# A change to a kernel

A Trainium2 kernel in raw Bass. Each change is traced through the code before it is run; then its result is given, and at the end why.

## The inputs

From the reference program:

~~~python
kernel_name = 'mk_vit_tower_cls_d1_tok_img768_r4_8ad60f'
~~~

The reference program's inputs, by name, type and shape:

~~~text
x: float32 [64, 3, 224, 224]
cls_tok: float32 [1, 1, 192]
L0_tok_W: float32 [192, 768]
L0_tok_b: float32 [192]
L0_attn_W_in: float32 [192, 768]
L0_attn_conv_w: float32 [4, 384, 384]
L0_attn_conv_b: float32 [384]
L0_attn_W_x: float32 [384, 32]
L0_attn_W_dt: float32 [384, 384]
L0_attn_b_dt: float32 [384]
L0_attn_A_log: float32 [384, 16]
L0_attn_D: float32 [384]
L0_attn_W_out: float32 [384, 192]
L0_attn_gamma: float32 [192]
L0_attn_beta: float32 [192]
L0_ffn_switch_w: float32 [192, 8]
L0_ffn_switch_b: float32 [8]
L0_ffn_w1: float32 [8, 192, 768]
L0_ffn_b1: float32 [8, 768]
L0_ffn_w2: float32 [8, 768, 192]
L0_ffn_b2: float32 [8, 192]
~~~

## The kernel

This version passes the check below. Parts that the changes do not touch are left out, as marked.

~~~python
from contextlib import ExitStack
import concourse.bass as bass
from concourse import mybir
F32 = mybir.dt.float32
I32 = mybir.dt.int32
BF16 = mybir.dt.bfloat16
U32 = mybir.dt.uint32
ALU = mybir.AluOpType
ACT = mybir.ActivationFunctionType
AX = mybir.AxisListType
ds = bass.ds
P = 128
# ... lines 13 to 15 left out
L = PATCHES + 1
TOK = IMAGES * L
N2 = 2 * L
# ... lines 19 to 25 left out
MB = INNER // P
NS = 16
# ... lines 28 to 43 left out
SP = 4
NG = NS // SP
NQ = P // 32
UNITS = MB * NG
BUFS = 4
REP = 16 * SP
DDU = 16 * MB * NQ
# ... lines 51 to 56 left out
def need(eng, sem, count):
    if not isinstance(count, int) or count > 0:
        eng.wait_ge(sem, count)
def build(nc, x, cls_tok, tok_w, tok_b, w_inx, w_zlo, w_zhi, conv_w, conv_b, w_x, w_dt, b_dt, a_log, d_skip, w_out, gamma,
# ... lines 61 to 64 left out
    ddu_dram = nc.dram_tensor("delta_du_scratch", (2, MB, 32, 2, NQ, N2), F32, kind="Internal").ap()
    with ExitStack() as ctx:
        def sb(name, shape, dt=F32):
            return ctx.enter_context(nc.sbuf_tensor(name, shape, dt))
        def sem(name):
            return ctx.enter_context(nc.semaphore(name))
# ... lines 71 to 77 left out
        pick = sb("pick", [P, 2 * NG, P], BF16)
# ... lines 79 to 84 left out
        neg_a = sb("neg_a", [P, UNITS * NQ])
# ... lines 86 to 95 left out
        def carve(parts, *shape):
            n = 1
            for k in shape:
                n *= k
            v = arena[0:parts, at[0]:at[0] + n]
            at[0] += n + n % 2
            if len(shape) == 2:
                v = v.rearrange("p (a b) -> p a b", a=shape[0])
            elif len(shape) == 3:
                v = v.rearrange("p (a b c) -> p a b c", a=shape[0], b=shape[1])
            elif len(shape) == 4:
                v = v.rearrange("p (a b c d) -> p a b c d", a=shape[0], b=shape[1], c=shape[2])
            return v
        patches = carve(P, KP, 2, L)
        h = [carve(H0, 4, DIM) for _ in range(2)]
        hn = carve(H0, 4, DIM)
        ob = carve(H0, 4, DIM)
        t_lo = carve(P, 2, L + 3)
        t_hi = carve(P, 2, L + 3)
        xz = [carve(P, 2 * MB, N2) for _ in range(2)]
        spv = carve(P, MB, N2)
        spe = carve(P, MB, N2)
        ddu = carve(P, MB, 2, N2)
# ... lines 119 to 125 stand in the diff
        hb = [carve(P, NQ, N2) for _ in range(BUFS)]
        rows = [carve(H0, 4, 2 * DIM) for _ in range(2)]
        h2_lo = carve(P, 4, H0)
        h2_hi = carve(P, 4, H0)
        st1, st2, st3 = (carve(H0, 4, 6) for _ in range(3))
        mv1, mv2, mv3 = (carve(H0, 4, 2) for _ in range(3))
        rs1, rs2, rs3 = (carve(H0, 4) for _ in range(3))
        nb1, nb2, nb3 = (carve(H0, 4) for _ in range(3))
        raw_taps = arena[:, hb_at:hb_at + TAPS * MB * INNER].rearrange("p (t k n) -> p t k n", t=TAPS, k=MB)
        raw_win = y.rearrange("p a b -> p (a b)")[:, 0:MB * DIM].rearrange("p (k n) -> p k n", k=MB)
        a_end = at[0]
        at[0] = 0
        ex = carve(H0, COLS, E)
        oh = carve(H0, E, COLS)
        member = carve(H0, E, COLS)
        place = carve(H0, E, COLS)
        sel = carve(H0, E, COLS)
# ... lines 143 to 155 left out
        before = carve(H0, H0)
# ... lines 157 to 162 left out
        lo_t, hi_t, mid_t, cnt, room = (carve(H0, E) for _ in range(5))
        lo_c, hi_c = carve(H0, E), carve(H0, E)
        gates = carve(H0, COLS, 2)
        tile_no = carve(1, TILES)
        tile_cmp = carve(1, TILES, E)
        tile_ex = carve(1, TILES).bitcast(I32)
        slot_id = carve(P, SC).bitcast(I32)
        sidx = [carve(H0, 8).bitcast(I32) for _ in range(2)]
        sval = [carve(H0, 8).bitcast(I32) for _ in range(2)]
        gidx = [carve(P, 2).bitcast(I32) for _ in range(GRING)]
        pidx = [carve(P, 2).bitcast(I32) for _ in range(2)]
        grow = [carve(P, 2, 2 * DIM) for _ in range(GRING)]
        ggate = [carve(P, 2, 2) for _ in range(GRING)]
        wp = [carve(P, W_HI + W_DOWN + KF) for _ in range(GRING)]
        b2r = [carve(P, DIM) for _ in range(GRING)]
        g_t = [carve(P, 2, TS) for _ in range(2)]
        hid = [carve(P, KF, TS) for _ in range(2)]
        mo = [carve(P, 2, DIM) for _ in range(2)]
        mt = [carve(P, 2, DIM) for _ in range(2)]
        assert max(a_end, at[0]) <= ARENA, (a_end, at[0])
# ... lines 183 to 189 stand in the diff
        ps_t = pb[7]
        ps_g = pb[3:5]
        ps_hid = (pb[0:2], pb[2:4])
        ps_last = pb[4:6]
        ps_out = pb[6]
        s_const = sem("consts_landed")
        s_taps = sem("raw_taps_landed")
        s_pool0 = sem("pool_consts_set")
        s_dve0 = sem("dve_consts_set")
        s_nega = sem("neg_a_ready")
        s_clsrow = sem("class_row_landed")
        s_pick = sem("pick_clear")
        s_vmm = sem("tap_product_done")
        s_vcopy = sem("tap_copied")
        s_patch = sem("patches_landed")
        s_tokmm = sem("tok_product_done")
        s_h = sem("h_ready")
        s_st1 = sem("stats1_ready")
        s_mv1 = sem("meanvar1_ready")
        s_rs1 = sem("rstd1_ready")
        s_hn = sem("hn_ready")
        s_trf = sem("front_transposed")
        s_trf_copied = sem("front_transposes_copied")
        s_gmm = sem("front_product_done")
        s_gev = sem("front_product_copied")
        s_x = sem("x_ready")
        s_z = sem("z_ready")
# ... lines 217 to 224 stand in the diff
        s_spc = sem("softplus_rest")
        s_spl = sem("softplus_ln")
        s_spd = sem("softplus_sum")
        s_delta = sem("delta_ready")
        s_du = sem("du_ready")
# ... lines 230 to 237 stand in the diff
        s_rep = [sem(f"delta_du_spread{m}") for m in range(MB)]
        s_oev = sem("out_product_copied")
        s_onorm = sem("out_normalised")
        s_ysum = sem("state_sum_done")
        s_yev = sem("y_ready")
        s_ysz = sem("y_gated")
        s_opmm = sem("out_product_done")
        s_st2 = sem("stats2_ready")
        s_mv2 = sem("meanvar2_ready")
        s_rs2 = sem("rstd2_ready")
        s_gam = sem("gamma_applied")
        s_hbeta = sem("residual_beta_ready")
        s_h2 = sem("h2_ready")
        s_st3 = sem("stats3_ready")
        s_mv3 = sem("meanvar3_ready")
        s_rs3 = sem("rstd3_ready")
# ... lines 254 to 291 left out
        OUT, TOKS, FT, CS, BT, ROUTE = 3, 9, 14, 16, 20, 22
        K_OF = (0, 1, 2, 5, 6, 7, 8, 11, 12, 13)
        def kbank(k, odd):
            return ps_k2[(k + odd) % 2]
# ... lines 296 to 302 left out
        def _(sp):
# ... lines 304 to 320 left out
            def store_rows(n, r):
                sp.wait_ge(s_rows, n + 1)
                t = rows_dram[ds(n * N2, N2), :].rearrange("(b t) d -> t b d", b=2)
# ... lines 324 to 326 left out
            def store_ddu(n, r):
                sp.wait_ge(s_du, n + 1)
                for m in range(MB):
                    for q in range(NQ):
# ... lines 331 to 333 left out
            def load_rep(n, r, m):
                need(sp, s_scan, 2 * UNITS * (n - 1) + 2 * NG * (m + 1))
                for j in range(SP):
                    sp.dma_start(rep[m][j * 32:(j + 1) * 32], ddu_dram[r, m]).then_inc(s_rep[m], 16)
            def body(i, r, front, tok):
# ... lines 339 to 341 left out
                if front:
# ... lines 343 to 390 left out
        @block.gpsimd
        def _(pool):
            pool.memset(ident[:, :], 0.0).then_inc(s_pool0, 1)
            for c, v in enumerate((-0.5, -1.0, EPS)):
                pool.memset(small[:, c, :], v).then_inc(s_pool0, 1)
            pool.wait_ge(s_pool0, 4)
            pool.affine_select(out=ident[:, :], in_=ident[:, :], compare_op=ALU.not_equal, fill=1.0, base=0,
                               pattern=[[-1, P]], channel_multiplier=1).then_inc(s_pool0, 1)
            def rstd(n, which):
                s_mv, mv, rs, nb, s_out, s_applied = ((s_mv1, mv1, rs1, nb1, s_rs1, s_hn), (s_mv2, mv2, rs2, nb2, s_rs2, s_onorm),
                                                      (s_mv3, mv3, rs3, nb3, s_rs3, s_rows))[which - 1]
                need(pool, s_applied, n)
                pool.wait_ge(s_mv, n + 1)
                pool.tensor_tensor(mv[:, :, 0], mv[:, :, 0], small[0:H0, 1, :], ALU.mult)
                pool.tensor_tensor(mv[:, :, 1], mv[:, :, 1], small[0:H0, 2, :], ALU.add).then_inc(s_var[which - 1], 1)
                pool.wait_ge(s_var[which - 1], n + 1)
# ... lines 407 to 418 stand in the diff
            def fill_rows(n, r):
                pool.wait_ge(s_h, 2 * (n + 1))
                need(pool, s_stored[r], 16 * (n - r))
                pool.tensor_tensor(rows[r][:, :, 0:DIM], h[r][:, :, :], bet[:, :].unsqueeze(1).to_broadcast([H0, 4, DIM]),
                                   ALU.add).then_inc(s_hbeta, 1)
            def gate_y(n, r, m):
                pool.wait_ge(s_yev, MB * n + m + 1)
                if m == 0:
                    pool.wait_ge(s_z, n + 1)
                pool.tensor_tensor(y[:, m, :], y[:, m, :], xz[r][:, MB + m, :], ALU.mult).then_inc(s_ysz, 1)
            def apply_gamma(n):
                pool.wait_ge(s_onorm, n + 1)
                pool.tensor_tensor(ob[:, :, :], ob[:, :, :], gam[:, :].unsqueeze(1).to_broadcast([H0, 4, DIM]),
                                   ALU.mult).then_inc(s_gam, 1)
            def add_residual(n, r):
                pool.wait_ge(s_gam, n + 1)
# ... lines 435 to 438 left out
                pool.tensor_tensor(spv[:, :, :], spv[:, :, :], spe[:, :, :], ALU.add).then_inc(s_spd, 1)
                pool.wait_ge(s_spd, n + 1)
                pool.wait_ge(s_spt, n + 1)
                pool.tensor_tensor(spv[:, :, :], spv[:, :, :], delta[:, :, :], ALU.subtract).then_inc(s_spc, 1)
            def make_delta(n, r):
                pool.wait_ge(s_spl, n + 1)
                pool.wait_ge(s_spc, n + 1)
                pool.tensor_tensor(delta[:, :, :], spv[:, :, :], du[:, :, :], ALU.add).then_inc(s_delta, 1)
                pool.wait_ge(s_delta, n + 1)
                pool.tensor_tensor(du[:, :, :], delta[:, :, :], xz[r][:, 0:MB, :], ALU.mult).then_inc(s_du, 1)
            def body(i, r, front, tokens):
                back = not isinstance(i, int) or i >= 1
                o = 1 - r
                n = i + 1
                for u in range(UNITS):
                    if back and u == 2:
# ... lines 455 to 464 stand in the diff
                        rest_bc(n, o)
                    if u == 6:
                        gate_y(i, r, 0)
                    if front and u == 7:
                        softplus_rest(n)
                        make_delta(n, o)
                    if tokens and u == 8:
                        rstd(i + 2, 1)
                    if back and u == 7:
                        apply_gamma(i - 1)
                        add_residual(i - 1, o)
                    if back and u == 10:
                        rstd(i - 1, 3)
                    if u == 10:
                        gate_y(i, r, 1)
            pool.wait_ge(s_pool0, POOL0)
            rstd(0, 1)
            rstd(1, 1)
# ... lines 483 to 488 stand in the diff
                body(i, 0, True, True)
                body(i + 1, 1, True, True)
# ... lines 491 to 497 stand in the diff
            add_residual(n, 1)
            rstd(n, 3)
            pool.wait_ge(s_stored[0], 16 * PAIRS)
            pool.wait_ge(s_stored[1], 16 * PAIRS)
            pool.wait_ge(s_lg, PAIRS)
            pool.memset(before, 1.0).then_inc(s_pool0, 1)
            pool.memset(every, 1.0).then_inc(s_pool0, 1)
            pool.memset(valid, 1.0).then_inc(s_pool0, 1)
            pool.memset(one_cols, 1.0).then_inc(s_pool0, 1)
            pool.iota(slot_id, [[0, SC]], base=NOBODY, channel_multiplier=0).then_inc(s_pool0, 1)
            pool.iota(ids.rearrange("p (b f) -> p b f", f=2), [[L, IMAGES], [HSTEP, 2]], base=0,
                      channel_multiplier=1).then_inc(s_pool0, 1)
            pool.iota(weights8, [[-1, E]], base=E, channel_multiplier=0,
                      allow_small_or_imprecise_dtypes=True).then_inc(s_pool0, 1)
            pool.iota(tile_no, [[1, TILES]], base=0, channel_multiplier=0,
                      allow_small_or_imprecise_dtypes=True).then_inc(s_pool0, 1)
# ... lines 514 to 567 left out
        def _(act):
# ... lines 569 to 571 left out
            act.activation(neg_a[:, :], neg_a[:, :], ACT.Copy, scale=-1.0).then_inc(s_nega, 1)
            def decays(n, k):
                m, g = k // (2 * NG), k // 2 % NG
                if k % (2 * NG) == 0:
                    act.wait_ge(s_rep[m], REP * (n + 1))
                need(act, s_scan, 2 * UNITS * n + k - 1)
                for f in range(2):
                    q = k % 2 * 2 + f
                    c = (m * NG + g) * NQ + q
                    d = rep[m][:, 0, q, :].rearrange("p (b t) -> p b t", b=2)[:, :, 1:L]
                    o = decay[k % 2][:, f * N2:(f + 1) * N2].rearrange("p (b t) -> p b t", b=2)[:, :, 1:L]
# ... lines 583 to 594 left out
            def copy_out(n, o, b):
                act.wait_ge(s_opmm, 2 * n + b + 1)
                if b == 0:
                    need(act, s_h2, n)
                act.activation(ob[:, 2 * b:2 * b + 2, :].rearrange("p f d -> p (f d)"), kbank(OUT + b, o)[0:H0, 0:2 * DIM],
                               ACT.Copy).then_inc(s_oev, 1)
            def out_norm(n, cs):
                normalise(n, lambda c: ob[:, c, :], lambda c: ob[:, c, :], rs2, nb2, s_rs2, s_onorm, cs)
            def row_norm(n, r):
                need(act, s_trb, 2 * (n - 1))
                normalise(n, lambda c: rows[r][:, c, DIM:2 * DIM], lambda c: rows[r][:, c, 0:DIM], rs3, nb3, s_rs3, s_rows,
                          range(4))
            def copy_front_t(n, o, b):
                act.wait_ge(s_trf, 2 * n + b + 1)
                if b == 0:
                    need(act, s_gmm, 10 * n)
                v = kbank(FT + b, o)
# ... lines 612 to 621 stand in the diff
                if t < BC:
                    if t == 0:
                        need(act, s_yev, MB * (n - 1))
# ... lines 625 to 632 stand in the diff
                elif t < Z:
                    m = t - DT
                    if m == 0:
                        need(act, s_delta, n)
                    act.activation(spv[:, m, :], src, ACT.Relu, bias=bdt[:, m:m + 1])
                    ins = act.activation(spe[:, m, :], src, ACT.Abs, bias=bdt[:, m:m + 1])
                else:
                    if t == Z:
                        need(act, s_ysz, MB * (n - 1))
                    ins = act.activation(xz[r][:, MB + t - Z, :], src, ACT.Copy)
                ins.then_inc(s_gev, 1)
            def middle_bc(n, r):
                act.wait_ge(s_bcrest, n + 1)
                act.activation(bc3[r][DLO:P], bcf[DLO:P], ACT.Copy).then_inc(s_bcmid, 1)
            def silu_x(n, r):
                act.wait_ge(s_gev, 10 * n + BC)
                act.activation(xz[r][:, 0:MB, :], xz[r][:, 0:MB, :], ACT.Silu).then_inc(s_x, 1)
# ... lines 650 to 659 left out
            def copy_back_t(n, o, b):
# ... lines 661 to 663 left out
                v = kbank(BT + b, o)
                act.activation(h2_lo[:, 2 * b:2 * b + 2, :], v[:, 0:2 * H0], ACT.Copy)
                act.activation(h2_hi[0:DLO, 2 * b:2 * b + 2, :], v[0:DLO, 2 * H0:4 * H0], ACT.Copy).then_inc(s_trb_copied, 1)
            def body(i, r, front, tokens):
                back = not isinstance(i, int) or i >= 1
                o = 1 - r
                n = i + 1
                for k in range(2 * UNITS):
                    decays(i, k)
                    if front:
# ... lines 674 to 679 left out
                        silu_z(i, r)
                    if back and k in (8, 9):
                        copy_out(i - 1, r, k - 8)
                    if front and k == 12:
                        middle_bc(n, o)
                    if back and k == 12:
                        out_norm(i - 1, (0, 1))
                    if front and k == 14:
                        softplus_exp(n)
                    if back and k == 14:
                        out_norm(i - 1, (2, 3))
                    if front and k == 15:
                        softplus_ln(n)
                    if tokens and k == 19:
                        front_norm(i + 2, r)
                    if tokens and k == 21:
# ... lines 696 to 708 stand in the diff
            act.wait_ge(s_dve0, CLEAR)
            front_norm(0, 0)
            copy_front_t(0, 0, 0)
            copy_front_t(0, 0, 1)
            for t in range(10):
                if t == BC:
                    silu_x(0, 0)
                copy_product(0, 0, t)
                if t == BC:
                    middle_bc(0, 0)
                if t == Z - 1:
# ... lines 720 to 726 stand in the diff
            for i in range(4):
                body(i, i % 2, True, True)
            with act.Fori(4, PAIRS - 3, 2) as i:
                body(i, 0, True, True)
                body(i + 1, 1, True, True)
            body(PAIRS - 2, 0, True, False)
            body(PAIRS - 1, 1, False, False)
            n = PAIRS - 1
            copy_out(n, 0, 0)
            copy_out(n, 0, 1)
            out_norm(n, range(4))
            row_norm(n, 1)
            copy_back_t(n, 0, 0)
            copy_back_t(n, 0, 1)
            act.wait_ge(s_exin, 1)
            act.activation(ex, ex, ACT.Exp).then_inc(s_exout, 1)
            def batch(t, r):
                need(act, s_scat[r], 16 * 8 * ((t - r) // 2) if isinstance(t, int) else 64 * (t - r))
                act.activation(sidx[r], desti[:, ds(t * 8, 8)], ACT.Copy)
                act.activation(sval[r], ids[:, ds(t * 8, 8)], ACT.Copy).then_inc(s_dest[r], 1)
# ... lines 747 to 752 left out
            def tile_copies(k, g):
                act.wait_ge(s_mtr, k + 1)
                need(act, s_m1, k - 1)
                act.activation(g_t[g % 2][:, 0, :], ps_t[:, 0:TS], ACT.Copy)
                act.activation(g_t[g % 2][0:DLO, 1, :], ps_t[0:DLO, TS:2 * TS], ACT.Copy)
                act.activation(g_t[g % 2][DLO:P, 1, :], ps_t[0:DLO, TS:2 * TS], ACT.Copy).then_inc(s_mtc, 1)
# ... lines 759 to 780 left out
        def _(pe):
# ... lines 782 to 792 left out
            def tok(n, o, b):
                if b == 0:
                    pe.wait_ge(s_patch, 16 * (n + 1))
                v = kbank(TOKS + b, o)
# ... lines 797 to 801 left out
            def front_t(n, o, b):
                pe.wait_ge(s_hn, n + 1)
                v = kbank(FT + b, o)
# ... lines 805 to 809 left out
            def conv(n, r, t):
                v = kbank(K_OF[t], 1 - r)
                c = slice(t * P, (t + 1) * P)
                pe.wait_ge(s_trf_copied, 2 * (n + 1))
                for k in range(TAPS):
                    pe.matmul(v[:, 0:N2], v_lo[:, k, c], t_lo[:, :, k:k + L], start=(k == 0), stop=False)
                for k in range(2):
                    mm = pe.matmul(v[:, 0:N2], v_hi[:, k, c], t_hi[:, :, 2 * k:2 * k + L], start=False, stop=(k == 1))
                mm.then_inc(s_gmm, 1)
            def bc(n, r):
                v = kbank(K_OF[BC], 1 - r)
                pe.wait_ge(s_x, n + 1)
                for k in range(MB):
                    mm = pe.matmul(v[:, 0:N2], wx[:, k].rearrange("p c n -> p (c n)"), xz[r][:, k, :], start=(k == 0),
                                   stop=(k == MB - 1))
                mm.then_inc(s_gmm, 1)
            def dt(n, r, t):
                v = kbank(K_OF[t], 1 - r)
                c = slice((t - DT) * P, (t - DT + 1) * P)
                for k in range(MB):
                    mm = pe.matmul(v[:, 0:N2], wdt[:, k, c], xz[r][:, k, :], start=(k == 0), stop=(k == MB - 1))
                mm.then_inc(s_gmm, 1)
            def z(n, r, t):
                v = kbank(K_OF[t], 1 - r)
# ... lines 834 to 852 stand in the diff
                mm.then_inc(s_ysum, 1)
            def out_product(n, o, b):
                if b == 0:
                    pe.wait_ge(s_ysz, MB * (n + 1))
                v = kbank(OUT + b, o)
                for f in range(2):
                    c = b * L + f * HSTEP
                    for k in range(MB):
                        mm = pe.matmul(v[0:H0, f * DIM:(f + 1) * DIM], y[:, k, c:c + H0], wout[:, k, :], start=(k == 0),
                                       stop=(k == MB - 1))
                mm.then_inc(s_opmm, 1)
            def back_t(n, r, o, b):
                pe.wait_ge(s_rows, n + 1)
                v = kbank(BT + b, o)
                for f in range(2):
                    src = rows[r][:, 2 * b + f, DIM:2 * DIM]
                    pe.transpose(v[:, f * H0:(f + 1) * H0], src[:, 0:P], ident[0:H0, 0:H0])
                    mm = pe.transpose(v[0:DLO, (2 + f) * H0:(3 + f) * H0], src[:, P:DIM], ident[0:H0, 0:H0])
                mm.then_inc(s_trb, 1)
            def router(n, o):
                pe.wait_ge(s_trb_copied, 2 * (n + 1))
                for c in range(4):
                    v = kbank(ROUTE, o)[0:H0, c * E:(c + 1) * E]
                    pe.matmul(v, h2_lo[:, c, :], sww_lo[:, :], start=True, stop=False)
                    mm = pe.matmul(v, h2_hi[:, c, :], sww_hi[:, :], start=False, stop=True)
                mm.then_inc(s_lgmm, 1)
            def body(i, r, front, tokens):
                back = not isinstance(i, int) or i >= 1
                o = 1 - r
# ... lines 882 to 896 stand in the diff
                        need(pe, s_lg, i - 1)
                        conv(n, o, 1)
                    if front and u == 2:
                        pe.wait_ge(s_gev, 10 * n + 1)
                        conv(n, o, 2)
                    if back and u == 3:
# ... lines 903 to 909 stand in the diff
                            pe.wait_ge(s_gev, 10 * n + 3)
                        out_product(i - 1, r, 1)
                    if front and u == 4:
                        need(pe, s_oev, 2 * i - 1)
                        bc(n, o)
                        need(pe, s_oev, 2 * i)
                        dt(n, o, DT)
                    if front and u == 5:
                        pe.wait_ge(s_gev, 10 * n + BC + 1)
                        dt(n, o, DT + 1)
                        pe.wait_ge(s_gev, 10 * n + DT + 1)
                        dt(n, o, DT + 2)
                    if tokens and u == 6:
                        pe.wait_ge(s_gev, 10 * n + DT + 2)
                        tok(i + 2, r, 0)
                    if tokens and u == 7:
                        pe.wait_ge(s_gev, 10 * n + DT + 3)
                        tok(i + 2, r, 1)
                    if front and u == 8:
                        if tokens:
                            pe.wait_ge(s_h, 2 * (i + 2) + 1)
                        else:
                            pe.wait_ge(s_gev, 10 * n + Z)
                        z(n, o, Z)
                        if tokens:
                            pe.wait_ge(s_h, 2 * (i + 3))
                        z(n, o, Z + 1)
                    if front and u == 9:
                        pe.wait_ge(s_gev, 10 * n + Z + 1)
                        z(n, o, Z + 2)
                    if tokens and u == 10:
                        pe.wait_ge(s_gev, 10 * n + Z + 2)
                        front_t(i + 2, r, 0)
                        pe.wait_ge(s_gev, 10 * n + Z + 3)
                        front_t(i + 2, r, 1)
                    if front and u == 10:
                        if tokens:
# ... lines 947 to 969 stand in the diff
            pe.wait_ge(s_pool0, POOL0)
            pe.wait_ge(s_dve0, CLEAR)
            pe.wait_ge(s_vcopy, VPROD)
            tok(0, 0, 0)
            tok(0, 0, 1)
            pe.wait_ge(s_h, 2)
            tok(1, 1, 0)
            tok(1, 1, 1)
            pe.wait_ge(s_h, 4)
            front_t(0, 0, 0)
            front_t(0, 0, 1)
            conv(0, 0, 0)
            conv(0, 0, 1)
            pe.wait_ge(s_gev, 1)
            conv(0, 0, 2)
            bc(0, 0)
            dt(0, 0, DT)
            pe.wait_ge(s_gev, BC + 1)
            dt(0, 0, DT + 1)
            pe.wait_ge(s_gev, DT + 1)
            dt(0, 0, DT + 2)
            pe.wait_ge(s_gev, DT + 2)
            z(0, 0, Z)
            pe.wait_ge(s_gev, DT + 3)
            z(0, 0, Z + 1)
# ... lines 995 to 1011 stand in the diff
                body(i, 0, True, True)
                body(i + 1, 1, True, True)
            body(PAIRS - 2, 0, True, False)
            body(PAIRS - 1, 1, False, False)
            n = PAIRS - 1
            state_sum(n, UNITS - 2)
            state_sum(n, UNITS - 1)
            pe.wait_ge(s_lg, n)
            out_product(n, 0, 0)
            out_product(n, 0, 1)
            pe.wait_ge(s_oev, 2 * PAIRS)
            back_t(n, 1, 0, 0)
            back_t(n, 1, 0, 1)
            router(n, 0)
            def rank(src):
                for half in range(2):
# ... lines 1028 to 1093 left out
        def _(dve):
# ... lines 1095 to 1114 left out
            dve.memset(pick[:, :, :], 0.0).then_inc(s_pick, 1)
            dve.wait_ge(s_pool0, POOL0)
            dve.wait_ge(s_pick, 1)
            for j in range(SP):
                v = slice(j * 32, (j + 1) * 32)
                if j in PIECES:
                    dve.tensor_copy(pick[v, :, :].rearrange("p g (j r) -> p (g j) r", j=SP),
                                    ident[v, v].unsqueeze(2).to_broadcast([32, 32, 32]))
                ins = dve.tensor_copy(gather_q[v, :], ident[v, v])
            ins.then_inc(s_dve0, 1)
            def embed(n, r, b):
                if b == 0:
                    need(dve, s_hbeta, n - 1)
                dve.wait_ge(s_tokmm, 2 * n + b + 1)
                dve.tensor_tensor(h[r][:, 2 * b:2 * b + 2, :], kbank(TOKS + b, r)[0:H0, 0:2 * DIM].rearrange(
                    "p (f d) -> p f d", f=2), tok_bias[:, :, :], ALU.add).then_inc(s_h, 1)
            def stats(n, src, st, mv, s_in, count, s_rs, s_st, s_mv):
                need(dve, s_rs, n)
                dve.wait_ge(s_in, count)
                for c in range(4):
                    ins = dve.bn_stats(st[:, c, :], src(c))
                ins.then_inc(s_st, 1)
                dve.wait_ge(s_clsrow, 16)
                dve.wait_ge(s_st, n + 1)
                for c in range(4):
                    ins = dve.bn_aggr(mv[:, c, :], st[:, c, :])
# ... lines 1141 to 1160 stand in the diff
                dve.tensor_tensor(bc3[r][v], bcf[v], bc3[r][v], ALU.subtract).then_inc(s_bc3, 1)
            def take_y(n, r, m):
                dve.wait_ge(s_ysum, UNITS * n + NG * (m + 1))
                if m == 0:
                    need(dve, s_opmm, 2 * n)
                dve.scalar_tensor_tensor(out=y[:, m, :], in0=xz[r][:, m, :], scalar=dsk[:, m:m + 1],
                                         in1=ps_y[:, 0:N2], op0=ALU.mult, op1=ALU.add).then_inc(s_yev, 1)
            def out_stats(n):
                stats(n, lambda c: ob[:, c, :], st2, mv2, s_oev, 2 * (n + 1), s_rs2, s_st2, s_mv2)
            def row_stats(n, r):
                stats(n, lambda c: rows[r][:, c, 0:DIM], st3, mv3, s_h2, n + 1, s_rs3, s_st3, s_mv3)
            def take_logits(n, o):
                dve.wait_ge(s_lgmm, n + 1)
                dve.tensor_tensor(logits[:, ds(4 * n, 4), :], kbank(ROUTE, o)[0:H0, 0:4 * E].rearrange(
                    "p (c e) -> p c e", c=4), swb[:, :].unsqueeze(1).to_broadcast([H0, 4, E]), ALU.add).then_inc(s_lg, 1)
            def softplus_t(n):
                dve.wait_ge(s_spe, n + 1)
                need(dve, s_ddu, DDU * n)
                dve.tensor_scalar(delta[:, :, :], spe[:, :, :], 1.0, -1.0, ALU.add, ALU.add).then_inc(s_spt, 1)
            def body(i, r, front, tokens):
# ... lines 1181 to 1189 stand in the diff
                        if k == 2:
                            take_y(i - 1, o, 2)
                        if k == 9:
                            out_stats(i - 1)
                        if k == 19:
                            row_stats(i - 1, o)
                    if k in (10, 18):
                        take_y(i, r, (k - 10) // 8)
                    if front:
                        if k == 13:
                            last_bc(i + 1, o)
                        if k == 14:
                            softplus_t(i + 1)
                    if tokens:
                        if k in (15, 16):
                            embed(i + 2, r, k - 15)
                        if k == 17:
# ... lines 1207 to 1233 left out
            def by_column(v):
                return v.unsqueeze(1).to_broadcast([H0, E, COLS])
            def by_expert(v):
                return v.unsqueeze(2).to_broadcast([H0, E, COLS])
            def last(v):
                return v.unsqueeze(2).to_broadcast([H0, COLS, E])
# ... lines 1240 to 1249 left out
            link(dve.tensor_tensor(prob, exv, rsum, ALU.mult))
            sel_c = sel.rearrange("p e c -> p (e c)").rearrange("p (c e) -> p c e", e=E)
            link(dve.tensor_tensor(sel_c, ex, last(exv), ALU.is_ge))
            link(dve.tensor_tensor(sel_c, sel_c, weights8.unsqueeze(1).to_broadcast([H0, COLS, E]), ALU.mult))
            link(dve.tensor_reduce(vmax, sel_c, AX.X, ALU.max))
            link(dve.tensor_tensor(oh, sel_c.rearrange("p c e -> p e c"), by_column(vmax), ALU.is_equal))
            link(dve.tensor_tensor(oh, oh, by_column(valid), ALU.mult))
            dve.tensor_tensor(member, oh, by_column(prob), ALU.mult).then_inc(s_ohr, 1)
            def ranks(times):
                dve.wait_ge(s_ranked, times)
                for e in range(E):
                    c = (e % 4) * COLS
                    ins = dve.tensor_tensor_scan(tot[:, e, :], one_cols, ps_g[e // 4][0:H0, c:c + COLS], 0.0, ALU.mult,
# ... lines 1263 to 1281 left out
            link(dve.tensor_tensor_scan(tile_end, one_cols[:, 0:E], tiles_e, 0.0, ALU.mult, ALU.add))
            link(dve.tensor_tensor(base_e, tile_end, tiles_e, ALU.subtract))
            link(dve.tensor_scalar(base_e, base_e, float(TS), None, ALU.mult))
            link(dve.tensor_tensor(place, place, by_expert(base_e), ALU.add))
            link(dve.tensor_tensor(place, place, oh, ALU.mult))
# ... lines 1287 to 1292 left out
            link(dve.scalar_tensor_tensor(out=destf, in0=destf, scalar=float(SC), in1=vmax, op0=ALU.mult, op1=ALU.add))
            link(dve.tensor_scalar(vmax, valid, -65536.0, 65536.0, ALU.mult, ALU.add))
            link(dve.tensor_tensor(destf, destf, vmax, ALU.add))
            dve.tensor_copy(desti, destf).then_inc(s_desti, 1)
            link(dve.tensor_tensor(tile_cmp, tile_no.unsqueeze(2).to_broadcast([1, TILES, E]),
                                   tile_end[0:1, :].unsqueeze(1).to_broadcast([1, TILES, E]), ALU.is_ge))
# ... lines 1299 to 1307 left out
            def halve(t):
# ... lines 1309 to 1314 left out
                chain(dve.tensor_scalar(mid_t, mid_t, 0.5, None, ALU.mult))
# ... lines 1316 to 1319 left out
                dve.scalar_tensor_tensor(out=lo_c, in0=total, scalar=float(CAP), in1=mid_t, op0=ALU.is_ge, op1=ALU.mult)
# ... lines 1321 to 1331 left out
            link(dve.tensor_scalar(room, ps_r[0][0:H0, 0:E], -1.0, float(CAP), ALU.mult, ALU.add))
            link(dve.tensor_tensor(sel, member, by_expert(lo_t), ALU.is_equal))
            dve.tensor_tensor(sel, sel, oh, ALU.mult).then_inc(s_tie, 1)
            ranks(2)
            link(dve.tensor_tensor(place, place, by_expert(room), ALU.is_lt))
            link(dve.tensor_tensor(place, place, sel, ALU.mult))
# ... lines 1338 to 1340 left out
            link(dve.tensor_tensor(gates[:, :, 0], prob, vmax, ALU.mult))
            link(dve.tensor_scalar(vmax, vmax, -1.0, 1.0, ALU.mult, ALU.add))
            dve.tensor_tensor(gates[:, :, 1], prob, vmax, ALU.mult).then_inc(s_gate, 1)
# ... lines 1344 to 1350 left out
            def kept_input(k, g, r):
                dve.wait_ge(s_gat[g], 64 * ((k - g) // GRING + 1) if isinstance(k, int) else 64 // GRING * (k - g) + 64)
                for f in range(2):
                    ins = dve.scalar_tensor_tensor(out=mt[r][:, f, :], in0=grow[g][:, f, DIM:2 * DIM],
                                                   scalar=ggate[g][:, f, 1:2], in1=grow[g][:, f, 0:DIM], op0=ALU.mult,
                                                   op1=ALU.add)
                ins.then_inc(s_keepx, 1)
            def finish(k, g, r):
# ... lines 1359 to 1362 left out
                dve.tensor_tensor(mo[r], ps_out[:, 0:2 * DIM].rearrange("p (f d) -> p f d", f=2),
                                  b2r[g].unsqueeze(1).to_broadcast([P, 2, DIM]), ALU.add).then_inc(s_mbias, 1)
                dve.wait_ge(s_mbias, k + 1)
                dve.wait_ge(s_keepx, k + 1)
                for f in range(2):
                    ins = dve.scalar_tensor_tensor(out=mo[r][:, f, :], in0=mo[r][:, f, :], scalar=ggate[g][:, f, 0:1],
                                                   in1=mt[r][:, f, :], op0=ALU.mult, op1=ALU.add)
# ... lines 1370 to 1385 left out
def kernel(x, cls_tok, L0_tok_W, L0_tok_b, L0_attn_W_in, L0_attn_conv_w, L0_attn_conv_b, L0_attn_W_x, L0_attn_W_dt,
# ... lines 1387 to 1407 left out
    arrays = {
# ... lines 1409 to 1420 left out
        "a_log": a(L0_attn_A_log).reshape(MB, NQ, 32, NG, SP).transpose(4, 2, 0, 3, 1).reshape(P, UNITS * NQ),
# ... lines 1422 to 1437 left out
~~~

## The check

Each version is built for the chip and then run in the instruction-level simulator with its race detector on. The run must end, and the outputs must be finite and agree with the reference within bounds. A version can fail by a data race, a semaphore race, a deadlock, NaN or inf, wrong values, a read of memory that it has not written, or a refusal by the build. The simulator fills memory that was never written with NaN and refuses most reads of bytes that still belong to an earlier tile.

## Change 1, to the kernel above

~~~diff
--- before.py
+++ after.py
@@ -119,7 +119,7 @@
         delta, du = ddu[:, :, 0, :], ddu[:, :, 1, :]
         rep = [carve(P, 2, NQ, N2) for _ in range(MB)]
         bcf = carve(P, N2)
-        c_rep = [carve(P, NG, N2) for _ in range(2)]
+        b_rep = [carve(P, NG, N2) for _ in range(2)]
         bc3 = [carve(P, L).bitcast(BF16) for _ in range(2)]
         y = carve(P, MB, N2)
         hb_at = at[0]
@@ -183,7 +183,7 @@
         banks = ctx.enter_context(nc.psum_tensor("banks", [P, 8 * 512], F32))
         pb = [banks[:, 512 * i:512 * (i + 1)] for i in range(8)]
         decay = [banks[:, 1024 * i + 512 - N2:1024 * i + 512 + N2] for i in range(2)]
-        ps_b, ps_y = pb[4:6]
+        ps_c, ps_y = pb[4:6]
         ps_k2 = pb[6:8]
         ps_r = pb[0:3]
         ps_k = pb[5:7]
@@ -217,8 +217,8 @@
         s_bcrest = sem("bc_rest_ready")
         s_bcmid = sem("bc_second_part_ready")
         s_bc3 = sem("bc_parts_ready")
-        s_bb = sem("b_spread")
-        s_cb = sem("c_spread")
+        s_cs = sem("c_spread")
+        s_bs = sem("b_spread")
         s_spa = sem("softplus_abs")
         s_spe = sem("softplus_exp")
         s_spt = sem("softplus_rounded")
@@ -230,8 +230,8 @@
         s_a = sem("decay_ready")
         s_bx = sem("bx_ready")
         s_scan = sem("scan_done")
-        s_mulp = sem("hc_by_gpsimd_ready")
-        s_cc = sem("c_copied")
+        s_mul = sem("hc_ready")
+        s_bcopy = sem("b_copied")
         s_pow = [sem(f"deviation_ready{i}") for i in range(3)]
         s_var = [sem(f"variance_ready{i}") for i in range(3)]
         s_ddu = sem("delta_du_stored")
@@ -407,12 +407,14 @@
                 pool.tensor_tensor(rs[:, :], mv[:, :, 1], small[0:H0, 0, :], ALU.pow).then_inc(s_pow[which - 1], 1)
                 pool.wait_ge(s_pow[which - 1], n + 1)
                 pool.tensor_tensor(nb[:, :], mv[:, :, 0], rs[:, :], ALU.mult).then_inc(s_out, 1)
-            def times_c(n, r, u):
-                pool.wait_ge(s_scan, 2 * (UNITS * n + u + 1))
-                pool.wait_ge(s_cc, NG * n + u % NG + 1)
-                v = hb[u % BUFS]
-                pool.tensor_tensor(v[:, :, :], v[:, :, :], c_rep[r][:, u % NG].unsqueeze(1).to_broadcast([P, NQ, N2]),
-                                   ALU.mult).then_inc(s_mulp, 1)
+            def times_b(n, r, u):
+                m = u // NG
+                if u % NG == 0:
+                    pool.wait_ge(s_rep[m], REP * (n + 1))
+                pool.wait_ge(s_bcopy, NG * n + u % NG + 1)
+                need(pool, s_ysum, UNITS * n + u - BUFS + 1)
+                pool.tensor_tensor(hb[u % BUFS][:, :, :], rep[m][:, 1], b_rep[r][:, u % NG].unsqueeze(1).to_broadcast([P, NQ, N2]),
+                                   ALU.mult).then_inc(s_bx, 1)
             def rest_bc(n, r):
                 pool.wait_ge(s_gev, 10 * n + BC + 1)
                 pool.tensor_tensor(bcf, bcf, bc3[r], ALU.subtract).then_inc(s_bcrest, 1)
@@ -455,10 +457,10 @@
                         gate_y(i - 1, o, 2)
                     if back and u == 5:
                         rstd(i - 1, 2)
-                    if u:
-                        times_c(i, r, u - 1)
-                    elif back:
-                        times_c(i - 1, o, UNITS - 1)
+                    if u + 1 < UNITS:
+                        times_b(i, r, u + 1)
+                    elif front:
+                        times_b(n, o, 0)
                     if u == 3:
                         fill_rows(i, r)
                     if front and u == 5:
@@ -483,6 +485,7 @@
             rest_bc(0, 0)
             softplus_rest(0)
             make_delta(0, 0)
+            times_b(0, 0, 0)
             for i in range(4):
                 body(i, i % 2, True, True)
             with pool.Fori(4, PAIRS - 3, 2) as i:
@@ -491,7 +494,6 @@
             body(PAIRS - 2, 0, True, False)
             body(PAIRS - 1, 1, False, False)
             n = PAIRS - 1
-            times_c(n, 1, UNITS - 1)
             gate_y(n, 1, 2)
             rstd(n, 2)
             apply_gamma(n)
@@ -612,10 +614,10 @@
                 act.activation(t_lo[:, b, 1:L + 1], v[:, 0:L], ACT.Copy)
                 act.activation(t_hi[0:DLO, b, 1:L + 1], v[0:DLO, L:2 * L], ACT.Copy)
                 act.activation(t_hi[DLO:P, b, 0:L], v[0:DLO, L:2 * L], ACT.Copy).then_inc(s_trf_copied, 1)
-            def copy_c(n, r, g):
-                act.wait_ge(s_cb, NG * n + g + 1)
-                need(act, s_mulp, UNITS * (n - 1))
-                act.activation(c_rep[r][:, g], kbank(CS + g, 1 - r)[:, 0:N2], ACT.Copy).then_inc(s_cc, 1)
+            def copy_kept(n, r, g):
+                act.wait_ge(s_bs, NG * n + g + 1)
+                need(act, s_bx, UNITS * (n - 1))
+                act.activation(b_rep[r][:, g], kbank(CS + g, 1 - r)[:, 0:N2], ACT.Copy).then_inc(s_bcopy, 1)
             def copy_product(n, r, t):
                 act.wait_ge(s_gmm, 10 * n + t + 1)
                 src = kbank(K_OF[t], 1 - r)[:, 0:N2]
@@ -625,8 +627,8 @@
                         need(act, s_du, n - 1)
                     ins = act.activation(xz[r][:, t, :], src, ACT.Identity, bias=cb[:, t:t + 1])
                 elif t == BC:
-                    need(act, s_cb, NG * (n - 1))
-                    need(act, s_bb, UNITS * (n - 1))
+                    need(act, s_bs, NG * (n - 1))
+                    need(act, s_cs, UNITS * (n - 1))
                     need(act, s_bc3, n)
                     act.activation(bcf, src, ACT.Copy)
                     ins = act.activation(bc3[r], src, ACT.Copy)
@@ -696,13 +698,13 @@
                         copy_front_t(i + 2, r, 0)
                         copy_front_t(i + 2, r, 1)
                     if front and k == 22:
-                        copy_c(n, o, 0)
-                        copy_c(n, o, 1)
+                        copy_kept(n, o, 0)
+                        copy_kept(n, o, 1)
                     if back and k == 22:
                         row_norm(i - 1, o)
                     if front and k == 23:
-                        copy_c(n, o, 2)
-                        copy_c(n, o, 3)
+                        copy_kept(n, o, 2)
+                        copy_kept(n, o, 3)
                     if back and k == 23:
                         copy_back_t(i - 1, r, 0)
                         copy_back_t(i - 1, r, 1)
@@ -720,7 +722,7 @@
                     softplus_exp(0)
                     softplus_ln(0)
             for g in range(NG):
-                copy_c(0, 0, g)
+                copy_kept(0, 0, g)
             front_norm(1, 1)
             copy_front_t(1, 1, 0)
             copy_front_t(1, 1, 1)
@@ -834,19 +836,19 @@
                 c = slice((t - Z) * P, (t - Z + 1) * P)
                 pe.matmul(v[:, 0:N2], wz_lo[:, c], t_lo[:, :, 1:L + 1], start=True, stop=False)
                 pe.matmul(v[:, 0:N2], wz_hi[:, c], t_hi[:, :, 1:L + 1], start=False, stop=True).then_inc(s_gmm, 1)
-            def spread_b(n, r, u):
+            def spread_each(n, r, u):
                 if u == 0:
                     pe.wait_ge(s_bc3, n + 1)
-                need(pe, s_bx, UNITS * n + u)
-                pe.matmul(ps_b[:, 0:N2], pick[:, u % NG, :], bc3[r], start=True, stop=True).then_inc(s_bb, 1)
-            def spread_c(n, r, g):
+                need(pe, s_mul, UNITS * n + u)
+                pe.matmul(ps_c[:, 0:N2], pick[:, NG + u % NG, :], bc3[r], start=True, stop=True).then_inc(s_cs, 1)
+            def spread_kept(n, r, g):
                 pe.wait_ge(s_bc3, n + 1)
-                pe.matmul(kbank(CS + g, 1 - r)[:, 0:N2], pick[:, NG + g, :], bc3[r], start=True, stop=True).then_inc(s_cb, 1)
+                pe.matmul(kbank(CS + g, 1 - r)[:, 0:N2], pick[:, g, :], bc3[r], start=True, stop=True).then_inc(s_bs, 1)
             def state_sum(n, u):
                 m, g = u // NG, u % NG
                 if g == 0:
                     need(pe, s_yev, MB * n + m)
-                pe.wait_ge(s_mulp, UNITS * n + u + 1)
+                pe.wait_ge(s_mul, UNITS * n + u + 1)
                 for q in range(NQ):
                     mm = pe.matmul(ps_y[q * 32:(q + 1) * 32, 0:N2], gather_q[:, :], hb[u % BUFS][:, q, :], start=(g == 0),
                                    stop=(g == NG - 1))
@@ -882,15 +884,15 @@
                 n = i + 1
                 for u in range(UNITS):
                     if u + 1 < UNITS:
-                        spread_b(i, r, u + 1)
+                        spread_each(i, r, u + 1)
                     elif front:
-                        spread_b(n, o, 0)
+                        spread_each(n, o, 0)
                     if u >= 2:
                         state_sum(i, u - 2)
                     elif back:
                         state_sum(i - 1, UNITS + u - 2)
                     if front and u == 0:
-                        need(pe, s_cc, NG * (i + 1))
+                        need(pe, s_bcopy, NG * (i + 1))
                         need(pe, s_trb_copied, 2 * (i - 1))
                         conv(n, o, 0)
                     if front and u == 1:
@@ -903,7 +905,7 @@
                         if front:
                             pe.wait_ge(s_gev, 10 * n + 2)
                         else:
-                            pe.wait_ge(s_cc, NG * n)
+                            pe.wait_ge(s_bcopy, NG * n)
                             pe.wait_ge(s_lg, i - 1)
                         out_product(i - 1, r, 0)
                         if front:
@@ -947,23 +949,23 @@
                             pe.wait_ge(s_trf_copied, 2 * (i + 2) + 1)
                         else:
                             pe.wait_ge(s_gev, 10 * n + Z + 3)
-                        spread_c(n, o, 0)
+                        spread_kept(n, o, 0)
                         if tokens:
                             pe.wait_ge(s_trf_copied, 2 * (i + 3))
-                        spread_c(n, o, 1)
+                        spread_kept(n, o, 1)
                     if front and u == 11:
-                        pe.wait_ge(s_cc, NG * n + 1)
-                        spread_c(n, o, 2)
-                        pe.wait_ge(s_cc, NG * n + 2)
-                        spread_c(n, o, 3)
+                        pe.wait_ge(s_bcopy, NG * n + 1)
+                        spread_kept(n, o, 2)
+                        pe.wait_ge(s_bcopy, NG * n + 2)
+                        spread_kept(n, o, 3)
                     if back and u == 11:
                         if front:
-                            pe.wait_ge(s_cc, NG * n + 3)
+                            pe.wait_ge(s_bcopy, NG * n + 3)
                         else:
                             pe.wait_ge(s_oev, 2 * i)
                         back_t(i - 1, o, r, 0)
                         if front:
-                            pe.wait_ge(s_cc, NG * n + 4)
+                            pe.wait_ge(s_bcopy, NG * n + 4)
                         back_t(i - 1, o, r, 1)
                         router(i - 1, r)
             pe.wait_ge(s_const, 16 * CONSTS)
@@ -995,17 +997,17 @@
             pe.wait_ge(s_gev, Z + 1)
             z(0, 0, Z + 2)
             pe.wait_ge(s_gev, Z + 2)
-            spread_c(0, 0, 0)
+            spread_kept(0, 0, 0)
             pe.wait_ge(s_gev, Z + 3)
-            spread_c(0, 0, 1)
-            pe.wait_ge(s_cc, 1)
-            spread_c(0, 0, 2)
-            pe.wait_ge(s_cc, 2)
-            spread_c(0, 0, 3)
-            pe.wait_ge(s_cc, 4)
+            spread_kept(0, 0, 1)
+            pe.wait_ge(s_bcopy, 1)
+            spread_kept(0, 0, 2)
+            pe.wait_ge(s_bcopy, 2)
+            spread_kept(0, 0, 3)
+            pe.wait_ge(s_bcopy, 4)
             front_t(1, 1, 0)
             front_t(1, 1, 1)
-            spread_b(0, 0, 0)
+            spread_each(0, 0, 0)
             for i in range(4):
                 body(i, i % 2, True, True)
             with pe.Fori(4, PAIRS - 3, 2) as i:
@@ -1141,20 +1143,18 @@
                 ins.then_inc(s_mv, 1)
             def front_stats(n, r):
                 stats(n, lambda c: h[r][:, c, :], st1, mv1, s_h, 2 * (n + 1), s_rs1, s_st1, s_mv1)
-            def bx(n, u):
-                m = u // NG
-                if u % NG == 0:
-                    dve.wait_ge(s_rep[m], REP * (n + 1))
-                dve.wait_ge(s_bb, UNITS * n + u + 1)
-                need(dve, s_ysum, UNITS * n + u - BUFS + 1)
-                dve.tensor_tensor(hb[u % BUFS][:, :, :], rep[m][:, 1],
-                                  ps_b[:, 0:N2].unsqueeze(1).to_broadcast([P, NQ, N2]), ALU.mult).then_inc(s_bx, 1)
             def scan(n, k):
                 dve.wait_ge(s_a, 2 * UNITS * n + k + 1)
                 if k % 2 == 0:
                     dve.wait_ge(s_bx, UNITS * n + k // 2 + 1)
                 v = hb[k // 2 % BUFS].rearrange("p q t -> p (q t)")[:, k % 2 * 2 * N2:(k % 2 + 1) * 2 * N2]
                 dve.tensor_tensor_scan(v, decay[k % 2], v, 0.0, ALU.mult, ALU.add).then_inc(s_scan, 1)
+            def times_c(n, u):
+                dve.wait_ge(s_cs, UNITS * n + u + 1)
+                dve.wait_ge(s_scan, 2 * (UNITS * n + u + 1))
+                v = hb[u % BUFS]
+                dve.tensor_tensor(v[:, :, :], v[:, :, :], ps_c[:, 0:N2].unsqueeze(1).to_broadcast([P, NQ, N2]),
+                                  ALU.mult).then_inc(s_mul, 1)
             def last_bc(n, r):
                 v = slice(P - 2 * NS, P)
                 dve.wait_ge(s_bcmid, n + 1)
@@ -1181,9 +1181,9 @@
                 back = not isinstance(i, int) or i >= 1
                 o = 1 - r
                 for k in range(2 * UNITS):
-                    if k % 2 == 0:
-                        bx(i, k // 2)
                     scan(i, k)
+                    if k % 2:
+                        times_c(i, k // 2)
                     if k == 0 and (not isinstance(i, int) or i >= 2):
                         take_logits(i - 2, o)
                     if back:
~~~

### Trace

1. Hunks in order.
- Carve: `c_rep` becomes `b_rep`, same shape `[P, NG, N2]`, two copies.
- PSUM: `ps_b` becomes `ps_c`, still `pb[4]`; `ps_y` stays `pb[5]`.
- Semaphores: `s_bb`/`s_cb` become `s_cs`/`s_bs`; `s_mulp`/`s_cc` become `s_mul`/`s_bcopy`.
- Pool: `times_c` is replaced by `times_b`, which writes `hb` from `rep[m][:, 1]` and `b_rep` and raises `s_bx`. It is called for u + 1 in each trip, with a call before the loop; the tail call is gone.
- ACT: `copy_c` becomes `copy_kept` (writes `b_rep`); the waits for the `BC` product are renamed.
- PE: `spread_b` becomes `spread_each` (C part into `ps_c`, waits on `s_mul`); `spread_c` becomes `spread_kept` (B part). `state_sum` waits on `s_mul`.
- DVE: `bx` is removed; `times_c` multiplies `hb` by `ps_c` and raises `s_mul`, called after `scan` at odd k.

2. Sizes. NS = 16 and SP = 4 give NG = 4. `K_OF` has ten entries, and the Z group ends at `z(n, o, Z + 2)`, so MB = 3 and UNITS = 12. `12 % 4 == 0`, so unit u always uses `hb[u % 4]`, also across pairs. SBUF space is unchanged by a rename of equal shape.

3. Legality. `times_b` on Pool reads `rep` and `b_rep` and writes `hb`, all carved from the SBUF arena; the Trainium skill (PSUM page) bars GpSimd from PSUM, and none is touched. `times_c` on DVE has one PSUM input, `ps_c`, and one SBUF input, `hb`, within the limit of one PSUM tensor input. `pick` has 2·NG groups, so indices 0..3 and NG..2NG−1 are in bounds.

4. Does `b_rep` have a writer before its first read? The call `times_b(0, 0, 0)` waits `s_bcopy >= 1`, raised by `copy_kept(0, 0, 0)`, which waits `s_bs >= 1` from `spread_kept(0, 0, 0)`. Overwriting copy r for pair n waits `need(act, s_bx, UNITS * (n - 1))`, which covers every reader of pair n − 2. Closed.

5. Is `rep[m]` reloaded under the new Pool reader? `load_rep` waits `s_scan` up to `2 * UNITS * (n - 1) + 2 * NG * (m + 1)`. Each unit's even scan waits `s_bx >= UNITS * n + k // 2 + 1`, so the counted scans imply that the Pool reads finished. Closed.

6. Is `hb` reused safely? For u = 4, `times_b` waits `s_ysum >= 1`, meaning `state_sum` of unit 0 is complete. `times_c` waits `s_scan >= 2 * (UNITS * n + u + 1)`, both halves scanned, before its in-place write. `state_sum` waits `s_mul`. Closed, as to races.

7. Is `ps_c` overwritten while DVE reads it? `spread_each(n, r, u)` does `need(pe, s_mul, UNITS * n + u)`, so all earlier multiplications are complete. The decay windows lie in banks 0 to 3 and `ps_y` in bank 5. Closed. The same wait, however, changes what PE must see before it moves on: formerly it was `s_bx`, raised by `bx` ahead of scan(2u). Now it is `s_mul`, raised after scan(2u + 1). Does DVE ever wait, between those two points, on something that PE issues later?

8. PE order in pair 0. Trip u begins with `spread_each(i, r, u + 1)`, waiting `s_mul >= u + 1`, then `state_sum(i, u - 2)`.
- u = 0: wait s_mul >= 1, raised at DVE k = 1.
- u = 2: wait s_mul >= 3 (k = 5), then state_sum(0), s_ysum = 1.
- u = 4: wait s_mul >= 5 (k = 9), then state_sum(2), s_ysum = 3.
- u = 5: wait s_mul >= 6, then state_sum(3), s_ysum = 4.

9. DVE order in pair 0. Each k does `scan(i, k)`, then `if k % 2: times_c(i, k // 2)`, then the rest. After k = 9, `times_c(0, 4)` has brought s_mul to 5. At k = 10, scan(10) needs s_a >= 11 and s_bx >= 6. The latter comes from Pool in trip u = 4, needing s_ysum >= 2, which is available. No `times_c` runs at an even k.
Then `if k in (10, 18): take_y(i, r, (k - 10) // 8)` calls `take_y(0, 0, 0)`, whose first line is `dve.wait_ge(s_ysum, UNITS * n + NG * (m + 1))`, that is s_ysum >= 4.

10. Can s_ysum reach 4? The fourth increment is that of state_sum(3), in PE trip u = 5, behind `spread_each(0, 0, 6)`. That call does `need(pe, s_mul, 6)`. The sixth increment of s_mul is that of `times_c(0, 5)`, at DVE k = 11, behind the k = 10 `take_y`. PE holds at s_mul = 5 and needs 6; DVE holds at s_ysum = 3 and needs 4. The printed code raises s_mul only in `times_c` and s_ysum only in `state_sum`, one per call. The wait sits in front of the matmul in PE's stream, and the reorder window described by the Trainium skill (TensorE page) only pulls weight loads ahead of matmuls, with matmuls in program order. It cannot carry state_sum(3) past an explicit wait.

11. Was this cycle open before the change? At k = 10 the removed `bx(0, 5)` ran before scan(10) and raised s_bx to 6. `spread_b(0, 0, 6)` was then released, PE reached state_sum(3), and `times_c` for unit 3 was on Pool, independent of the DVE block. So the cycle comes from the new wait and the new place of the multiplication.

12. Remaining places. At k = 18 `take_y` needs s_ysum >= 8 from state_sum(7), in PE trip 9 behind s_mul >= 10, raised only at k = 19: the same cycle. At k = 2 of a later pair, `take_y(i - 1, o, 2)` needs state_sum(i − 1, 11), in PE trip 1 behind s_mul >= 12i + 2, raised at k = 3: again. For ACT, `copy_front_t` at k = 21 follows `decays(i, 21)`, and PE trip 10 needs only scan 21, so that closes. The ACT trips of the convolution and dt copies are in left-out lines; a stall there could only hang the kernel earlier.

13. Weighing. The data orders in steps 4 to 7 hold, so no race is found ahead of the stall. The cycle in steps 8 to 10 lies in pair 0, before any output is complete, and depends on fixed program order and exact counts, not on timing. The forecast is a deadlock: DVE at k = 10 waiting for the fourth state sum, PE waiting for the sixth multiplication, and the other engines stopping behind them.

Verdict before the run: it deadlocks (chance of passing: 2 in 100).

### Result

The version deadlocked.

~~~text
DeadlockException: Deadlock detected!
simulate(): machine quiescent with 57 timeline(s) still parked — deadlock:
  core 0 I-110: parked on SemWait { wait: SyncWait { sync_type: semaphore, id: 134, ant_name: Some("du_ready"), wait_mode: sem_ge_imm, wait_value: Some(2), wait_reg: None }, receive_overhead_ns: 0 }
  core 0 I-1788: parked on SemWait { wait: SyncWait { sync_type: semaphore, id: 118, ant_name: Some("front_product_done"), wait_mode: sem_ge_imm, wait_value: Some(16), wait_reg: None }, receive_overhead_ns: 8 }
  core 0 I-3656: parked on SemWait { wait: SyncWait { sync_type: semaphore, id: 138, ant_name: Some("hc_ready"), wait_mode: sem_ge_imm, wait_value: Some(6), wait_reg: None }, receive_overhead_ns: 29 }
[cut]
~~~

## Trying a fix

Step 10 found this cycle: in the cut message, "hc_ready" at 6 is PE's `spread_each(0, 0, 6)`. "front_product_done" at 16 and "du_ready" at 2 are waits behind it. Trips must do `state_sum` and their products before that wait, which also frees step 12's two places.

~~~diff
--- before.py
+++ after.py
@@ -884,8 +884,4 @@
                 n = i + 1
                 for u in range(UNITS):
-                    if u + 1 < UNITS:
-                        spread_each(i, r, u + 1)
-                    elif front:
-                        spread_each(n, o, 0)
                     if u >= 2:
                         state_sum(i, u - 2)
@@ -969,4 +965,8 @@
                         back_t(i - 1, o, r, 1)
                         router(i - 1, r)
+                    if u + 1 < UNITS:
+                        spread_each(i, r, u + 1)
+                    elif front:
+                        spread_each(n, o, 0)
             pe.wait_ge(s_const, 16 * CONSTS)
             pe.wait_ge(s_pool0, POOL0)
~~~

Trip 5 now reaches `state_sum(3)` with `s_mul` at 5, available after k = 9, so `take_y` at k = 10 is released; k = 18 and k = 2 close likewise. The `s_mul` wait still protects `ps_c`. The new risk is that `times_c(u + 1)` at k = 2u + 3 needs all of trip u; the printed waits permit that, but ACT's left-out copy places could still stall. A pass is likely. Chance of passing: 86 in 100.

The patched version passed the check.

The run confirms that the patched order ends, without a reported race and with values in bounds; it was not run on a chip. The patch cures the cycle, but adds more order than needed. "Trips must do `state_sum` and their products before that wait" is too strong: the cycle needs only `state_sum` ahead. Moving `take_y` behind the next `times_c` is another place, untested.

## Why change 1 failed

The deciding rule comes from the code: each stream meets its waits in program order, so a wait must not stand ahead of work that the engine raising its semaphore needs first. Before the change the spread waited for `s_bx`, which `bx` raised at the even k, ahead of `take_y`. A chip would hang too (not run), since the Trainium skill's TensorE page lets only weight loads move ahead of matmuls.

The trace in hindsight. Steps 8 to 10 decided it, and their counts hold when recomputed.

Step 12's further cycles, at k = 18 and at k = 2 of later pairs, follow from the same order in the failing version, but the run never got there. The patched version has neither, as `state_sum` comes first in every trip. Step 12 left open the ACT copies in omitted lines. The passing run settles that they do not by themselves hang the kernel, even with each spread behind its trip's products. Step 2 inferred MB = 3 from `K_OF` and the Z calls. The value 6 does not test UNITS = 12, since in pair 0 the term `UNITS * n` is zero.

To carry over. When a wait moves to a later event, list what the in-order stream holds behind that wait, and check whether the event depends, directly or through other engines, on one of those items.
